# A change to a kernel

A Trainium2 kernel in raw Bass. Each change is traced through the code before it is run; then its result is given, and at the end why.

## The inputs

From the reference program:

~~~python
kernel_name = 'mk_decoder_preln_d1_seqx_r8_20c5a9'
~~~

The reference program's inputs, by name, type and shape:

~~~text
x: float32 [8, 128, 128]
ctx_1024: float32 [8, 128, 128]
L0_attn_Wq: float32 [128, 128]
L0_attn_Wk: float32 [128, 128]
L0_attn_Wv: float32 [128, 128]
L0_attn_Wo: float32 [128, 128]
L0_attn_log_c: float32 []
L0_attn_log_beta: float32 []
L0_xattn_igate_kernel: float32 [384, 4]
L0_xattn_igate_bias: float32 [4]
L0_xattn_fgate_kernel: float32 [384, 4]
L0_xattn_fgate_bias: float32 [4]
L0_xattn_outnorm_scale: float32 [128]
L0_ffn_router_w: float32 [8, 128]
L0_ffn_gate_w: float32 [8, 128, 256]
L0_ffn_gate_b: float32 [8, 256]
L0_ffn_up_w: float32 [8, 128, 256]
L0_ffn_up_b: float32 [8, 256]
L0_ffn_down_w: float32 [8, 256, 128]
L0_ffn_down_b: float32 [8, 128]
~~~

## The kernel

This version passes the check below. Parts that the changes do not touch are left out, as marked.

~~~python
import numpy as np
import concourse.bass as bass
from concourse import mybir
from contextlib import ExitStack
B, S, D = 8, 128, 128
NT = B * S
H, DH = 16, 8
XH, XD = 4, 32
E, F, FC = 8, 256, 2
CB = 4
NCH = B // CB
CT = CB * S
PB = 2
NP = B // PB
PT_ = PB * S
AFTER = {13: [("front", 0)], 14: [("front", 1)], 15: [("front", 2)], 16: [("front", 3)], 17: [("front", 4)],
         18: [("rows", 0)], 19: [("rows", 1)]}
HALF = S // 2
NU = 2 * B
UW = 768
SLOTS = 8
LN_EPS, ATT_EPS, HEAD_EPS = 1e-5, 1e-8, 1e-6
FAR = 1e30
C_ID = 0
C_BLK = 128
C_CM = 256
C_NSEL = 320
C_COL = C_NSEL + XH
(K_ONE, K_C, K_G1, K_G2, K_M3, K_M36, K_EPS, K_SEPS, K_R8, K_HALF, K_1, K_HEPS, K_EPSB) = range(13)
C_IOTA = C_COL + 16
C_TOT = C_IOTA + CB * E
B_ID = 0
B_SEL = 128
B_SEL2 = B_SEL + 8
B_MASK = B_SEL2 + 2 * S
B_SLOT = B_MASK + S
B_TOT = B_SLOT + 4
LN_SHIFT = float(np.exp(2 * (0.693 - 0.25)))
def constants():
# ... lines 40 to 61 left out
    c[:, C_IOTA:] = np.tile(np.arange(E), CB)[None, :]
# ... lines 63 to 74 left out
def head_rows():
    p = np.arange(128)
    return (8 * (p // 32 % 2) + 2 * (p % 4) + p // 64) * DH + p // 4 % DH
def stack_rows():
    r = np.zeros((128, 4, PT_), np.float32)
    row = np.arange(128)
    r[(row // DH % SLOTS == 6) & (row % DH >= 3) & (row % DH < 6)] = 1.0
    return r.astype(mybir.dt.np(mybir.dt.bfloat16))
def decoder_layer(nc, x, ctx, ctx_t, wq_t, wk_t, wv_t, wo_t, log_c, log_beta, ig_k, ig_b, fg_k, fg_b,
# ... lines 84 to 87 left out
    ALU, ACT, AX = mybir.AluOpType, mybir.ActivationFunctionType, mybir.AxisListType
    es = ExitStack()
    with es:
        def sb(name, shape, dt=fp32):
            return es.enter_context(nc.sbuf_tensor(name, shape, dt))
        def over(old, shape, dt=fp32, at=0):
            n = int(np.prod(shape[1:]))
            axes = " ".join("abcd"[:len(shape) - 1])
            flat = old[0:shape[0], at:at + n]
            flat = flat if dt == fp32 else flat.bitcast(dt)
            return flat.rearrange(f"p ({axes}) -> p {axes}", **dict(zip("abcd", shape[1:])))
        def sem(name):
            return es.enter_context(nc.semaphore(name))
        q_dram = nc.dram_tensor("q_split", [NP, 4, SLOTS, DH, 4, PT_], bf16, kind="Internal").ap()
        k_dram = nc.dram_tensor("k_split", [NP, SLOTS, 2, 2, DH, 4, PT_], bf16, kind="Internal").ap()
        n_dram = nc.dram_tensor("n_split", [NP, 2, 2, DH, 4, PT_], bf16, kind="Internal").ap()
# ... lines 104 to 130 left out
        mv = sb("mv", [128, 2, CB, 2])
        rs = sb("rs", [128, 2, 5, CB])
# ... lines 133 to 190 left out
        hst = over(dist_mem, [128, 8, CB * XH], at=6 * NT + 640)
# ... lines 192 to 205 left out
        P1 = es.enter_context(nc.psum_tensor("P1", [128, 2, 512], fp32))
        P2 = es.enter_context(nc.psum_tensor("P2", [128, 2, 512], fp32))
        P3 = es.enter_context(nc.psum_tensor("P3", [128, 2, 512], fp32))
        PO = es.enter_context(nc.psum_tensor("PO", [128, 512], fp32))
        PM = es.enter_context(nc.psum_tensor("PM", [128, 512], fp32))
# ... lines 211 to 222 left out
        sm = {n: sem(n) for n in names}
# ... lines 224 to 228 left out
            def __init__(self, i, k):
                self.i, self.k = i, k
            def __add__(self, d):
                return At(self.i, self.k + d)
            def __sub__(self, d):
                return At(self.i, self.k - d)
            def there(self):
                return self.i is not None or 0 <= self.k < NU
            def n(self, more=0):
                v = self.k + more
                if self.i is None:
                    return v if v > 0 else None
                assert v > 0, "a wait on a register stays above zero"
                return self.i * 4 + v
            def batch(self, more=0):
                v = 2 * (self.k // 4) + (self.k % 2) + more
                if self.i is None:
                    return v
                assert v > 0, "a wait on a register stays above zero"
                return self.i * 2 + v
            def ends_batch(self):
                return self.k % 4 >= 2 and self.there()
        def wait(eng, name, n):
            if n is None or (isinstance(n, int) and n <= 0):
                return
            eng.wait_ge(sm[name], n)
        def pass_waits(eng):
            eng.sem_inc(sm["passed"], 1)
        def steps(eng, step, first, last, lo, hi, after):
            for s in range(first, lo):
                step(At(None, s))
            with eng.Fori(0, (hi - lo + 1) // 4) as i:
                for j in range(4):
                    step(At(i, lo + j))
            for s in range(hi + 1, NU + 5):
                if s <= last:
                    step(At(None, s))
                after(s)
        def linker(eng, name):
            count = [0]
            def link(ins):
                count[0] += 1
                ins.then_inc(sm[name], 1)
                eng.wait_ge(sm[name], count[0])
            return link
        NO = {(k, c): 2 * k + c for k in range(3) for c in range(NCH)}
        def chunk(t, c):
            return t[:, c * CB:(c + 1) * CB, :]
        def tok(t, c, b=None):
            return t[:, c * CT:(c + 1) * CT] if b is None else t[:, c * CT + b * S:c * CT + (b + 1) * S]
        def wide(t, *shape):
            return t.broadcast_to(list(shape))
        def load_stack(sp, bp, k):
            n = bass.ds(bp, 1)
            for j in range(2):
                r = slice(j * HALF, (j + 1) * HALF)
                q = q_dram[n, 2 * j + k].rearrange("a s d g (m t) -> (a s d) (g m) t", t=HALF)
                sp.dma_start(sq_[k][r, :, j, :], q).then_inc(stack_in[k], 16)
                sp.dma_start(sk_[k][r, :, :], k_dram[n, :, j, k].rearrange("a s d g t -> (a s) d (g t)")).then_inc(stack_in[k], 16)
                last = slice(j * HALF + HALF - DH, (j + 1) * HALF)
                sp.dma_start(sn_[k][last, :, :], n_dram[n, j, k].rearrange("a d g t -> (a d) (g t)")).then_inc(stack_in[k], 16)
        def load_values(sp, bp, k):
            sp.dma_start(v_st[k][:, :, :], vab[:, bass.ds(bp * PB, PB), k, :]).then_inc(sm[f"v{k}_in"], 16)
        def front_banks(c):
            return (P1[:, 0, :], P1[:, 1, :]) if c == 0 else (P3[:, 0, :], P3[:, 1, :])
        def exp_bank(m):
            return (P1 if m < CB else P3)[:, m % 2, :]
        def cross_bank(m):
            return (PO, PM)[m % 2][:, :] if m < CB else P1[:, m % 2, :]
        def back_banks(c):
            return (PM[:, :], PO[:, :]) if c == 0 else (P3[:, 0, :], P3[:, 1, :])
        @block.sync
        def _(sp):
# ... lines 302 to 324 left out
            sp.wait_ge(sm["stack0"], 32)
            for c in range(NCH):
                sp.wait_ge(sm["split_done"], c + 1)
                sp.wait_ge(sm["low_done"], 2 * c + 2)
# ... lines 329 to 354 left out
            def next_stack(bp, k):
                sp.wait_ge(sm["d2_full"], bp * 4 + (2 * k - 2))
                sp.wait_ge(sm["n1_full"], bp * 4 + (2 * k - 2))
                load_stack(sp, bp, k)
            def next_values(bp, k):
                sp.wait_ge(sm["pv_done"], bp * 4 + (2 * k - 2))
                load_values(sp, bp, k)
            for k in range(2):
                next_stack(1, k)
            with sp.Fori(2, NP) as bp:
                for k in range(2):
                    next_stack(bp, k)
                    next_values(bp - 1, k)
            for k in range(2):
                next_values(NP - 1, k)
            for c in range(NCH):
                sp.wait_ge(sm["y_done"], E * (c + 1))
                sp.dma_start(out.rearrange("b s d -> s b d")[:, c * CB:(c + 1) * CB, :],
                             chunk(acc, c)).then_inc(sm["out_done"], 16)
            sp.wait_ge(sm["out_done"], 16 * NCH)
        @block.gpsimd
        def _(pool):
            link = linker(pool, "chain_p")
            pool.memset(eps_col[:, :], LN_EPS)
            pool.memset(wg_raw[:, :, :], 0.0).then_inc(sm["init_done"], 1)
            link(pool.memset(vab[:, :, :, :], 0.0))
# ... lines 381 to 388 left out
            pool.wait_ge(sm["cb_in"], 16)
            for c in range(NCH):
                pool.tensor_copy(split[c][:, 0, 7, :], cb[:, B_SLOT:B_SLOT + 1].to_broadcast([128, CT]))
                pool.tensor_copy(split[c][:, 1, 6, :], cb[:, B_SLOT + 1:B_SLOT + 2].to_broadcast([128, CT]))
            for c in range(NCH):
                for s in range(2):
                    pool.wait_ge(sm["split_c"], 2 * c + s + 1)
# ... lines 396 to 399 left out
            def step(s):
                g = s - 1
                if g.there():
                    wait(pool, "dist_done", g.n(1))
                    for i in range(2):
# ... lines 405 to 407 left out
                        cm = cf[:, C_CM:C_CM + HALF].unsqueeze(1).broadcast_to([128, 2, HALF])
                        pool.tensor_tensor(wideq, wideq, cm, ALU.add)
                        last = pool.tensor_tensor(near, near, cm, ALU.add)
                    last.then_inc(sm["causal_done"], 1)
                g = s + 1
                if g.there():
                    wait(pool, "e2_done", g.n(1))
                    wait(pool, "dist_done", g.n(-1))
                    pass_waits(pool)
                    pool.tensor_scalar(m_gt[:, g.k % 2, :], e2[:, g.k % 2, :], 4.0 - ATT_EPS, None,
                                       ALU.is_gt).then_inc(sm["gt_done"], 1)
            def zeros(s):
                if s == 5:
                    for n in range(NP):
                        pool.wait_ge(stored[n], 96)
                    pool.memset(arow[:, :], 0.0)
                    pool.memset(w1_mem[:, :], 0.0)
                    pool.memset(xblk[0][:, :, :, :], 0.0).then_inc(sm["xblk0"], 1)
            for s in range(-1, 7):
                step(At(None, s))
                zeros(s)
            with pool.Fori(0, 2) as i:
                for j in range(4):
                    step(At(i, 7 + j))
            for s in range(15, NU + 1):
                step(At(None, s))
            pool.memset(xblk[1][:, :, :, :], 0.0).then_inc(sm["xblk0"], 1)
            pool.wait_ge(sm["ctx_in"], 32)
            pool.tensor_copy(ctx1[:, :, :, 0:XD], ctx_sb[:, :, :].rearrange("p b (h d) -> p b h d", h=XH)).then_inc(sm["par_a"], 1)
            pool.wait_ge(sm["exp_in"], 48)
            def prepare(z, e, slot):
                w = wgu[:, bass.ds(e, 1), :, :].rearrange("p a g f -> p (a g f)")
                hi = whi[:, slot].rearrange("p g f -> p (g f)")
                lo = wlo[:, slot].rearrange("p g f -> p (g f)")
                if not isinstance(z, int) or z >= 2:
                    pool.wait_ge(sm["gu_full"], z * 2 - 2)
                pool.tensor_copy(hi, w).then_inc(sm["whi_done"], 1)
                pool.wait_ge(sm["whi_done"], z + 1)
                pass_waits(pool)
                pool.tensor_tensor(lo, w, hi, ALU.subtract).then_inc(sm["w_ready"], 1)
            prepare(0, 0, 0)
            prepare(1, 1, 1)
            with pool.Fori(1, E // 2) as i:
                for j in range(2):
                    prepare(i * 2 + j, i * 2 + j, j)
            with pool.Fori(0, E // 2) as i:
                for j in range(2):
                    prepare(i * 2 + (E + j), i * 2 + j, j)
        @block.scalar
        def _(act):
            link = linker(act, "chain_a")
            A = act.activation
            act.preload_act_table_set("natural_log_exp_and_others")
            def parameters():
                act.wait_ge(sm["cf_in"], 16)
                act.wait_ge(sm["par_in"], 32)
                link(A(par_w[:, 0, :], par[:, :], ACT.Abs))
                link(A(par_w[:, 1, :], par_w[:, 0, :], ACT.Exp, scale=-1.0))
                A(par_w[:, 2, :], par_w[:, 1, :], ACT.Ln, bias=col(K_1)).then_inc(sm["par_ln"], 1)
            def rstd_start(n, var, eps, done, before, store):
                act.wait_ge(sm[before], n)
                link(A(store[0], var, ACT.Ln, bias=eps))
                A(store[1], store[0], ACT.Exp, scale=-0.5).then_inc(sm[done], 1)
            def norm_rstd(n):
                wait(act, "xn_done", CB * (n - 1))
                rstd_start(CB * (n + 1), mv[:, n % 2, :, 1], eps_col[:, :], "r0_done", "mv_done",
                           (rs[:, n % 2, 0, :], rs[:, n % 2, 1, :]))
            def evacuate_xT(n, src, dst):
                act.wait_ge(sm["tr_full"], n + 1)
                A(dst, src, ACT.Copy).then_inc(sm["xT_done"], 1)
            act.wait_ge(sm["init_done"], 1)
            norm_rstd(NO[0, 0])
            parameters()
            evacuate_xT(NO[0, 0], PM[:, :], tok(xT, 0))
            norm_rstd(NO[0, 1])
            for c in range(NCH):
                wait(act, "split_b", 2 * c)
                wait(act, "nrm_full", 2 * c)
                for s in range(2):
                    act.wait_ge(sm["qk_full"], 2 * c + s + 1)
                    sign = 1.0 if s == 0 else -2.0
                    A(split[c][:, s, 0:3, :] if s == 0 else split[c][:, s, 1:6:2, :],
                      P1[:, s, :].unsqueeze(1).broadcast_to([128, 3, CT]), ACT.Copy, scale=sign)
                    A(qkf[:, s, :], P1[:, s, :], ACT.Copy, scale=sign).then_inc(sm["qkf_done"], 1)
                    A(qk_sq[:, s, :], P1[:, s, :], ACT.Square).then_inc(sm["sq_done"], 1)
                if c == 0:
                    evacuate_xT(NO[0, 1], PM[:, :], tok(xT, 1))
                act.wait_ge(sm["v_full"], c + 1)
                act.wait_ge(sm["init_done"], 2)
# ... lines 497 to 510 left out
                for s in range(2):
                    act.wait_ge(sm["nrm_full"], 2 * c + s + 1)
                    bias = {} if s == 0 else {"bias": col(K_C)}
                    A(u0[:, s, :], P2[:, s, :], ACT.Identity, scale=coef[:, :], **bias)
                    A(wn[:, s, :], P2[:, s, :], ACT.Identity, scale=coef[:, :], **bias).then_inc(sm["wn_done"], 1)
            def step(s):
                u, t = s + 1, s - 3
                p = u.k % 2
                ps1, ps2 = (P[:, :, 0:384] for P in (P1, P2))
                def row(t, w=None):
                    r = t[:, :] if w is None else t[:, w, :]
                    return r.rearrange("p (i n) -> p i n", i=2)
                if u.there():
# ... lines 524 to 560 left out
            def front(c, k):
                n = NO[1, c]
                if k == 0:
                    norm_rstd(n)
                if k == 2:
                    act.wait_ge(sm["tr_full"], n + 1)
                    A(tok(xT, c), front_banks(c)[0], ACT.Copy).then_inc(sm["xT_done"], 1)
                if k == (2 if c == 0 else 5):
                    act.wait_ge(sm["xblk0"], c + 1)
                    for h in range(XH):
# ... lines 571 to 586 left out
            def rows(m):
                act.wait_ge(sm["ex_full"], m + 1)
                wait(act, "cT_done", m - 1)
                for h in range(XH):
                    last = A(dT[:, m % 2, h, :], exp_bank(m)[:, h * S:(h + 1) * S], ACT.Exp,
                             bias=aT[:, m // CB, m % CB, h:h + 1])
                last.then_inc(sm["dT_done"], 1)
            def back(c, k):
                n = NO[2, c]
                if k == 0:
                    act.wait_ge(sm["hc_done"], c + 1)
                    A(hq[:, :, :], hc[:, :, :], ACT.Square).then_inc(sm["hq_done"], 1)
                if k == 1:
                    rstd_start(c + 1, hst[:, 2, :], col(K_HEPS), "hr_done", "hvar_done", (hst[:, 3, :], hst[:, 4, :]))
                if k == 2:
                    norm_rstd(n)
                if k == 4:
                    evacuate_xT(n, back_banks(c)[0], tok(x3T, c))
                    act.wait_ge(sm["xT_done"], n + 1)
                    A(tok(xhi, c), tok(x3T, c), ACT.Copy).then_inc(sm["xhi_done"], 1)
                if k == 5:
                    act.wait_ge(sm["re_done"], c + 1)
                    A(rt[:, 2, :, :], rt[:, 1, :, :], ACT.Exp).then_inc(sm["rexp_done"], 1)
                if k == 6:
                    act.wait_ge(sm["wT_full"], c + 1)
                    wait(act, "bias_full", c)
                    A(wtsT[:, :], back_banks(c)[0][0:E, :], ACT.Copy).then_inc(sm["wT_done"], 1)
            def silu(z, e):
                for f in range(FC):
                    n = z * 2 + (f + 1)
                    act.wait_ge(sm["gu_full"], n)
                    wait(act, "h_done", n - 2)
                    P = (P1, P2)[f]
                    pass_waits(act)
                    A(sil[:, f, :], P[:, 0, :], ACT.Silu,
                      bias=gub[:, 0, bass.ds(e * FC + f, 1)]).then_inc(sm["sil_done"], 1)
            def after(s):
                for stage, k in AFTER.get(s, ()):
                    front(0, k) if stage == "front" else rows(k)
            steps(act, step, -1, NU + 4, 5, 12, after)
            front(1, 0)
            rows(2)
            front(1, 2)
            rows(3)
            front(1, 3)
            front(1, 5)
            back(0, 0)
            back(0, 1)
            front(1, 4)
            rows(4)
            back(0, 2)
            rows(5)
            rows(6)
            back(0, 4)
            rows(7)
            back(0, 5)
            for z in range(E):
                silu(z, z)
                for k in {0: (6,), 1: (0,), 2: (1,), 3: (2,), 5: (4,), 6: (5,), 7: (6,)}.get(z, ()):
                    back(0 if z == 0 else 1, k)
            with act.Fori(0, E) as e:
                silu(e + E, e)
        @block.vector
        def _(dve):
            link = linker(dve, "chain_d")
            V = dve
            V.memset(sq_[0][:, :, :, :], 0.0)
            V.memset(sq_[1][:, :, :, :], 0.0).then_inc(sm["zeroed"], 1)
            def parameters():
                dve.wait_ge(sm["par_in"], 32)
                dve.wait_ge(sm["cf_in"], 16)
                link(V.tensor_scalar(par_w[:, 3, :], par[:, :], 0.0, None, ALU.max))
                dve.wait_ge(sm["par_ln"], 1)
                link(V.tensor_tensor(par_w[:, 3, :], par_w[:, 3, :], par_w[:, 2, :], ALU.add))
                V.tensor_scalar(nbeta[:, :], par_w[:, 3, 1:2], 0.5, -0.25, ALU.add, ALU.mult)
                V.scalar_tensor_tensor(coef[:, :], par_w[:, 3, 0:1], col(K_C), col(K_ONE), ALU.mult,
                                       ALU.add).then_inc(sm["coef_done"], 1)
            def refine(var, eps, r0, t, r):
                link(V.tensor_tensor(t, r0, r0, ALU.mult))
                link(V.scalar_tensor_tensor(t, var, eps, t, ALU.add, ALU.mult))
                link(V.tensor_scalar(t, t, -0.5, 1.5, ALU.mult, ALU.add))
                link(V.tensor_tensor(r, r0, t, ALU.mult))
            def norm_stats(n, src, c):
                p = n % 2
                for b in range(CB):
                    last = V.bn_stats(bst[:, p, b, :], src[:, c * CB + b, :])
                link(last)
                for b in range(CB):
                    V.bn_aggr(mv[:, p, b, :], bst[:, p, b, :]).then_inc(sm["mv_done"], 1)
            def norm_rows(n, src, c):
                p = n % 2
                dve.wait_ge(sm["r0_done"], n + 1)
                refine(mv[:, p, :, 1], LN_EPS, rs[:, p, 1, :], rs[:, p, 2, :], rs[:, p, 4, :])
                wait(dve, "tr_full", n)
                for b in range(CB):
                    V.tensor_scalar(xn[:, b, :], src[:, c * CB + b, :], mv[:, p, b, 0:1], rs[:, p, 4, b:b + 1],
                                    ALU.subtract, ALU.mult).then_inc(sm["xn_done"], 1)
            for c in range(NCH):
                dve.wait_ge(x_in[c], 16)
                norm_stats(NO[0, c], x_sb, c)
                norm_rows(NO[0, c], x_sb, c)
                if c == 0:
                    parameters()
            for c in range(NCH):
                for s in range(2):
                    sp_ = split[c][:, s]
                    first = sp_[:, s, :]
                    mid = sp_[:, 3:5, :] if s == 0 else sp_[:, 2:5:2, :]
                    dve.wait_ge(sm["qkf_done"], 2 * c + s + 1)
                    wait(dve, "low_done", 2 * c)
                    V.tensor_tensor(r1[:, s, :], qkf[:, s, :], first, ALU.subtract).then_inc(sm["split_b"], 1)
                    dve.wait_ge(sm["split_b"], 2 * c + s + 1)
                    V.tensor_copy(mid, r1[:, s, :].unsqueeze(1).broadcast_to([128, 2, CT])).then_inc(sm["split_c"], 1)
                for s in range(2):
                    dve.wait_ge(sm["wn_done"], 2 * c + s + 1)
                    link(V.scalar_tensor_tensor(w1[:, s, :], u0[:, s, :], col(K_G1), wn[:, s, :], ALU.mult, ALU.add))
                    link(V.tensor_copy(u1[:, s, :], w1[:, s, :]))
                    dst = split[c][:, 0, 6, :] if s == 0 else ksl[:, :]
                    link(V.scalar_tensor_tensor(dst, u1[:, s, :], col(K_G2), w1[:, s, :], ALU.mult, ALU.add))
                V.tensor_scalar(split[c][:, 1, 7, :], ksl[:, :], col(K_M3), None, ALU.mult)
                V.tensor_scalar(nsl[:, c, :], ksl[:, :], col(K_M36), None, ALU.mult).then_inc(sm["split_done"], 1)
            def step(s):
                def row(t, w):
                    return t[:, w, :].rearrange("p (i n) -> p i n", i=2)
# ... lines 711 to 720 left out
                if s.there():
# ... lines 722 to 724 left out
                    wait(dve, "dist_done", s.n(-1))
                    V.scalar_tensor_tensor(row(da, p), row(l1, p), 2.0, n1, ALU.mult, ALU.add).then_inc(sm["da_done"], 1)
                    wait(dve, "ge_done", s.n(1))
                    wait(dve, "wt_done", s.n(1))
# ... lines 729 to 733 left out
                if s.there():
                    wait(dve, "sel_done", s.n(1))
                    wait(dve, "lp_done", s.n(-1))
                    V.scalar_tensor_tensor(prod[:, p, :], e2[:, p, :], ATT_EPS, wt[:, p, :], ALU.add,
                                           ALU.mult).then_inc(sm["prod_done"], 1)
                if low.there():
                    wait(dve, "causal_done", low.n(1))
# ... lines 741 to 746 left out
                if t.ends_batch():
                    dve.wait_ge(sm["o_rec_done"], t.batch(1))
                    V.tensor_tensor(o_n[:, bl, :, :], o_sb[:, :, 0:DH],
                                    o_rec[:, :].unsqueeze(2).broadcast_to([128, H, DH]), ALU.mult).then_inc(sm["o_done"], 1)
                if low.there():
                    wait(dve, "nm0_done", low.n(1))
# ... lines 753 to 755 left out
                if t.ends_batch():
                    dve.wait_ge(sm["wo_full"], t.batch(1))
                    b = bass.ds(t.batch(1) - 1, 1)
                    V.tensor_tensor(x1[:, b, :].rearrange("p a d -> p (a d)"), PM[:, 0:128],
                                    x_sb[:, b, :].rearrange("p a d -> p (a d)"), ALU.add).then_inc(sm["x1_done"], 1)
                if near.there():
                    wait(dve, "e2_done", near.n(1))
                    wait(dve, "sel_done", near.n(-1))
                    V.tensor_scalar(m_ge[:, near.k % 2, :], e2[:, near.k % 2, :], ATT_EPS, 0.01, ALU.add,
                                    ALU.is_ge).then_inc(sm["ge_done"], 1)
                if low.there():
# ... lines 767 to 779 left out
            def front(c, k):
                n = NO[1, c]
                if k == 0:
                    if c == 0:
                        dve.wait_ge(sm["misc_in"], 160)
                        link(V.tensor_copy(wg[:, 0, :], wg_raw[:, 0, :]))
                        V.tensor_tensor(wg[:, 1, :], wg_raw[:, 1, :], wg_raw[:, 2, :], ALU.add).then_inc(sm["wg_done"], 1)
                    dve.wait_ge(sm["x1_done"], CB * (c + 1))
                    norm_stats(n, x1, c)
                if k == 1:
                    norm_rows(n, x1, c)
                if k == 3:
                    fr = slice(32, 36)
                    dve.wait_ge(sm["abs_done"], c + 1)
                    link(V.tensor_scalar(frow[fr, 1, :], front_banks(c)[1][fr, :], gb[fr, :], 0.0, ALU.add, ALU.min))
                    dve.wait_ge(sm["l1p_done"], c + 1)
                    link(V.tensor_tensor(lf[:, :], frow[fr, 1, :], frow[fr, 0, :], ALU.subtract))
                    for b in range(CB):
                        cols = slice(b * S, (b + 1) * S)
                        last = V.tensor_tensor_scan(cs[:, cols], col(K_1, slice(0, 4)).to_broadcast([4, S]), lf[:, cols], 0.0, ALU.mult, ALU.add)
                    link(last)
                if k == (3 if c == 0 else 5):
                    wait(dve, "rT_full", c)
                    dve.wait_ge(sm["xblk0"], 1)
                    link(V.scalar_tensor_tensor(arow[0:4, :], front_banks(c)[1][0:4, :], gb[0:4, :], cs[:, :], ALU.add, ALU.subtract))
                    for b in range(CB):
                        cols = slice(b * S, (b + 1) * S)
                        last = V.tensor_tensor_scan(runmax[c][:, cols], arow[0:4, cols], arow[0:4, cols], -3e38, ALU.max, ALU.max)
                    link(last)
                    V.tensor_tensor(arow[32:36, :], cs[:, :], runmax[c][:, :], ALU.add).then_inc(sm["a_done"], 1)
            def rows(m):
                dve.wait_ge(sm["qk2_full"], m + 1)
                dve.wait_ge(sm["dT_done"], m + 1)
                wait(dve, "hh_full", m - 1)
                V.scalar_tensor_tensor(cT[:, m % 2].rearrange("p h s -> p (h s)"), P2[:, m % 2, :], XD ** -0.5,
                                       dT[:, m % 2].rearrange("p h s -> p (h s)"), ALU.mult,
                                       ALU.mult).then_inc(sm["cT_done"], 1)
            def outs(m):
                dve.wait_ge(sm["hh_full"], m + 1)
                V.tensor_copy(hs[:, m % CB, :, :],
                              cross_bank(m)[:, 0:132].rearrange("p (h n) -> p h n", h=XH)).then_inc(sm["hs_done"], 1)
            def back(c, k):
                n = NO[2, c]
                full = [128, CB * XH, XD]
                if k == 0:
                    dve.wait_ge(sm["hs_done"], CB * (c + 1))
                    dve.wait_ge(sm["enm_done"], c + 1)
                    hall = hs[:, :, :, :].rearrange("p b h n -> p (b h) n")
                    enm_ = enm[:, c, :, :].rearrange("p b h -> p (b h)")
                    link(V.scalar_tensor_tensor(hden[:, 0, :], hall[:, :, XD], -1.0, enm_, ALU.mult, ALU.max))
                    link(V.tensor_tensor(hden[:, 0, :], hden[:, 0, :], hall[:, :, XD], ALU.max))
                    link(V.tensor_scalar(hden[:, 1, :], hden[:, 0, :], 1e-6, None, ALU.add))
                    link(V.reciprocal(hden[:, 2, :], hden[:, 1, :]))
                    link(V.tensor_tensor(hn[:, :, :], hall[:, :, 0:XD], hden[:, 2, :].unsqueeze(2).broadcast_to(full), ALU.mult))
                    link(V.tensor_reduce(hst[:, 0, :], hn[:, :, :], AX.X, ALU.add))
                    link(V.tensor_scalar(hst[:, 1, :], hst[:, 0, :], 1.0 / XD, None, ALU.mult))
                    V.tensor_tensor(hc[:, :, :], hn[:, :, :], hst[:, 1, :].unsqueeze(2).broadcast_to(full), ALU.subtract).then_inc(sm["hc_done"], 1)
                if k == 1:
                    dve.wait_ge(sm["hq_done"], c + 1)
                    link(V.tensor_reduce(hst[:, 5, :], hq[:, :, :], AX.X, ALU.add))
                    V.tensor_scalar(hst[:, 2, :], hst[:, 5, :], 1.0 / XD, None, ALU.mult).then_inc(sm["hvar_done"], 1)
                if k == 2:
                    dve.wait_ge(sm["hr_done"], c + 1)
                    refine(hst[:, 2, :], HEAD_EPS, hst[:, 4, :], hst[:, 6, :], hst[:, 7, :])
                    link(V.tensor_tensor(hn[:, :, :], hc[:, :, :], hst[:, 7, :].unsqueeze(2).broadcast_to(full), ALU.mult))
                    hb = hn[:, :, :].rearrange("p (b h) n -> p b (h n)", b=CB)
                    link(V.tensor_tensor(hb, hb, scale_row[:, :].unsqueeze(1).broadcast_to([128, CB, D]), ALU.mult))
                    link(V.tensor_tensor(chunk(x2, c), chunk(x1, c), hb, ALU.add))
                    norm_stats(n, x2, c)
                if k == 3:
                    norm_rows(n, x2, c)
                if k == 4:
                    dve.wait_ge(sm["xhi_done"], c + 1)
                    V.tensor_tensor(tok(xlo, c), tok(x3T, c), tok(xhi, c), ALU.subtract).then_inc(sm["xhl_done"], 1)
                if k == 5:
                    dve.wait_ge(sm["lg_full"], c + 1)
                    V.tensor_copy(lg[:, :, :], back_banks(c)[1][:, 0:CB * E].rearrange("p (b e) -> p b e", b=CB)).then_inc(sm["lg_done"], 1)
                    dve.wait_ge(sm["lg_done"], c + 1)
                    for b in range(CB):
                        last = V.max(top[:, b, :], lg[:, b, :])
                    link(last)
                    for b in range(CB):
                        V.max_index(topi[:, b, :], top[:, b, :], lg[:, b, :])
                    all_ = [128, CB, E]
                    link(V.tensor_tensor(rt[:, 1, :, :], lg[:, :, :], top[:, :, 0:1].broadcast_to(all_), ALU.subtract))
                    V.tensor_copy(rt[:, 0, :, 0:2], topi[:, :, 0:2]).then_inc(sm["re_done"], 1)
                    dve.wait_ge(sm["re_done"], c + 1)
                    iota = cf[:, C_IOTA:C_IOTA + CB * E].rearrange("p (b e) -> p b e", b=CB)
                    V.tensor_tensor(rt[:, 3, :, :], iota, rt[:, 0, :, 0:1].broadcast_to(all_), ALU.is_equal)
                    link(V.tensor_tensor(rt[:, 4, :, :], iota, rt[:, 0, :, 1:2].broadcast_to(all_), ALU.is_equal))
                    link(V.tensor_tensor(rt[:, 3, :, :], rt[:, 3, :, :], rt[:, 4, :, :], ALU.add))
                    dve.wait_ge(sm["rexp_done"], c + 1)
                    link(V.tensor_tensor(rt[:, 4, :, :], rt[:, 2, :, :], rt[:, 3, :, :], ALU.mult))
                    V.tensor_reduce(rsum[:, 0, :], rt[:, 2, :, :], AX.X, ALU.add)
                    link(V.tensor_reduce(rsum[:, 1, :], rt[:, 4, :, :], AX.X, ALU.add))
                    link(V.scalar_tensor_tensor(rsum[:, 2, :], rsum[:, 0, :], 1e-9, rsum[:, 1, :], ALU.mult, ALU.add))
                    link(V.reciprocal(rsum[:, 3, :], rsum[:, 2, :]))
                    V.tensor_tensor(chunk(wts, c), rt[:, 4, :, :], rsum[:, 3, :].unsqueeze(2).broadcast_to(all_), ALU.mult).then_inc(sm["wts_done"], 1)
                if k == 7:
                    dve.wait_ge(sm["bias_full"], c + 1)
                    V.tensor_tensor(chunk(acc, c), chunk(x2, c), back_banks(c)[1].rearrange("p (b d) -> p b d", b=CB),
                                    ALU.add).then_inc(sm["acc_done"], 1)
            def hidden(z, e, slot):
                for f in range(FC):
                    dve.wait_ge(sm["sil_done"], z * 2 + (f + 1))
                    if not isinstance(z, int) or z >= 2:
                        dve.wait_ge(sm["y_full"], z - 1)
                    V.scalar_tensor_tensor(hT[:, 2 * slot + f, :], (P1, P2)[f][:, 1, :],
                                           gub[:, 1, bass.ds(e * FC + f, 1)], sil[:, f, :], ALU.add,
                                           ALU.mult).then_inc(sm["h_done"], 1)
            def weigh(z, e, c, slot):
                dve.wait_ge(sm["y_full"], z + 1)
                if not isinstance(z, int) or z >= 1:
                    dve.wait_ge(sm["y_done"], z)
                P = (PO, PM)[slot]
                for b in range(CB):
                    t = c * CB + b
                    last = V.scalar_tensor_tensor(acc[:, t, :], P[:, b * D:(b + 1) * D], wts[:, t, bass.ds(e, 1)],
                                                  acc[:, t, :], ALU.mult, ALU.add)
                last.then_inc(sm["y_done"], 1)
            def after(s):
                for stage, k in AFTER.get(s, ()):
                    front(0, k) if stage == "front" else rows(k)
            steps(dve, step, -1, NU + 4, 5, 12, after)
            front(1, 0)
            outs(0)
            rows(2)
            front(1, 1)
            outs(1)
            rows(3)
            outs(2)
            outs(3)
            back(0, 0)
            front(1, 3)
            back(0, 1)
            front(1, 5)
            rows(4)
            back(0, 2)
            rows(5)
            outs(4)
            back(0, 3)
            rows(6)
            outs(5)
            rows(7)
            outs(6)
            back(0, 4)
            outs(7)
            back(0, 5)
            for z in range(E + 1):
                hidden(z, z % E, z % 2)
                if z == 0:
                    back(0, 7)
                else:
                    weigh(z - 1, z - 1, 0, (z - 1) % 2)
                for k in {0: (0,), 1: (1,), 2: (2,), 3: (3,), 5: (4,), 6: (5,), 8: (7,)}.get(z, ()):
                    back(1, k)
            dve.wait_ge(sm["acc_done"], NCH)
            with dve.Fori(0, E // 2 - 1) as i:
                for j in range(2):
                    hidden(i * 2 + (E + 1 + j), i * 2 + (1 + j), (1 + j) % 2)
                    weigh(i * 2 + (E + j), i * 2 + j, 1, j)
            hidden(2 * E - 1, E - 1, 1)
            weigh(2 * E - 2, E - 2, 1, 0)
            weigh(2 * E - 1, E - 1, 1, 1)
        @block.tensor
        def _(pe):
            def mm(out_, lhsT, rhs, start=True, stop=True, **more):
                return nc.tensor.matmul(out_, lhsT, rhs, start=start, stop=stop, **more)
            def transpose_rows(n, P):
                pe.wait_ge(sm["xn_done"], CB * (n + 1))
                for b in range(CB):
                    last = mm(P[:, b * S:(b + 1) * S], xn[:, b, :], ident, is_transpose=True)
                last.then_inc(sm["tr_full"], 1)
            pe.wait_ge(sm["cf_in"], 16)
            pe.wait_ge(sm["wqkv_in"], 48)
            others = wv_sb[:, :].rearrange("p (m q n) -> p m q n", m=4, q=2)[:, :, 1, :]
            for c in range(NCH):
                if c == 0:
                    transpose_rows(NO[0, 0], PM)
                pe.wait_ge(sm["xT_done"], NO[0, c] + 1)
                for s, w in enumerate((wq_sb, wk_sb)):
                    wait(pe, "sq_done", 2 * c)
                    mm(P1[:, s, :], w[:, :], tok(xT, c)).then_inc(sm["qk_full"], 1)
                if c == 0:
                    transpose_rows(NO[0, 1], PM)
                wait(pe, "v_done", c)
                for b in range(CB):
                    mm(P3[:, 0, b * S:(b + 1) * S], tok(xT, c, b), wv_sb[:, :])
                for b in range(CB):
                    last = mm(P3[HALF:128, 1, b * 64:(b + 1) * 64], tok(xT, c, b)[:, 0:HALF], others)
# ... lines 970 to 974 left out
            def scores(u, P, right, done):
                k, bl = u.k % 4 // 2, u.k % 2
                keys = bl * S
                for g in range(4):
                    i, j = g // 2, g % 2
                    q = [sq_[k][:, (g * PB + bl) * 2 + m].rearrange("p h t -> p (h t)") for m in range(2)]
                    mm(P[:, i, j * S:(j + 1) * S], q[1], right[k][:, g, keys:keys + S])
                    last = mm(P[:, i, 2 * S + j * HALF:2 * S + (j + 1) * HALF], q[0], right[k][:, g, keys:keys + HALF])
                last.then_inc(sm[done], 1)
            def pair_count(u, each):
                m = (u.k // 4 + 1) * each
                return m if u.i is None else u.i * each + m
            def step(s):
                u = s + 1
# ... lines 989 to 1007 left out
                if t.there():
# ... lines 1009 to 1014 left out
                    elif v == 3:
                        o = t.batch()
                    else:
                        o = None
                    if o is not None:
                        wait(pe, "o_copied", o)
                    out_ = PO[:, bl * 144:(bl + 1) * 144]
                    for i in range(2):
# ... lines 1023 to 1028 left out
                        for h in range(2):
                            w = pT[:, t.k % 2, i * 384 + 2 * S + h * HALF:i * 384 + 2 * S + (h + 1) * HALF]
                            first = 2 * (4 * k + 2 * i) + h
                            dst = out_[0:HALF, first * 9:first * 9 + 36].rearrange("p (q n) -> p q n", n=18)[:, :, 0:9] \
                                if first * 9 + 36 <= 144 else None
                            if dst is None:
                                dst = out_[0:HALF, (first - 1) * 9:(first - 1) * 9 + 36].rearrange(
                                    "p (q n) -> p q n", n=18)[:, :, 9:18]
# ... lines 1037 to 1049 left out
                if t.there():
                    wait(pe, "shift_done", t.n(1))
                    wait(pe, "pT_done", t.n())
                    for i in range(2):
                        for q in range(3):
# ... lines 1055 to 1058 left out
                            pick = cb[:, at:at + 1].to_broadcast([128, S]) if q < 2 \
                                else cb[:, B_SEL2 + i * S:B_SEL2 + (i + 1) * S]
                            last = mm(P3[:, i, cols], pick, shift[:, :], start=False)
                    last.then_inc(sm["t_full"], 1)
# ... lines 1063 to 1075 left out
            def front(c, k):
                if k == 1:
                    pe.wait_ge(sm["e2_done"] if c == 0 else sm["pT_done"], NU)
                    transpose_rows(NO[1, c], front_banks(c)[0])
                if k == 2:
                    pe.wait_ge(sm["ctx_in"], 32)
                    pe.wait_ge(sm["wg_done"], 1)
                    pe.wait_ge(sm["xT_done"], NO[1, c] + 1)
                    G = front_banks(c)[1]
                    mm(G[0:36, :], wg[:, 0, :], tok(xT, c), stop=False)
# ... lines 1086 to 1092 left out
            def rows(m):
                c, b = m // CB, m % CB
                if b == 0:
                    pe.wait_ge(sm["aT_done"], c + 1)
                    pe.wait_ge(sm["sel_done"], NU)
                if m % CB >= 2:
                    pe.wait_ge(sm["dT_done"], m - 1)
                for h in range(XH):
                    mm(exp_bank(m)[:, h * S:(h + 1) * S], ident_b, cb[:, B_MASK:B_MASK + S], stop=False)
                    pick = cf[:, C_NSEL + h:C_NSEL + h + 1].to_broadcast([128, S])
                    last = mm(exp_bank(m)[:, h * S:(h + 1) * S], pick, runmax_all[c][:, b * S:(b + 1) * S],
                              start=False)
                last.then_inc(sm["ex_full"], 1)
                wait(pe, "cT_done", m - 1)
                mm(P2[:, m % 2, :], tok(ctxT, c, b), xblk[c][:, b].rearrange("p h s -> p (h s)")).then_inc(sm["qk2_full"], 1)
            def outs(m):
                if m == 0:
                    pe.wait_ge(sm["par_a"], 1)
                    pe.wait_ge(sm["o_copied"], B)
                    pe.wait_ge(sm["x1_done"], B)
                if m == CB:
                    pe.wait_ge(sm["dT_done"], CB)
                pe.wait_ge(sm["cT_done"], m + 1)
                if m % CB >= 2:
                    pe.wait_ge(sm["hs_done"], m - 1)
                for h in range(XH):
                    last = mm(cross_bank(m)[:, h * 33:(h + 1) * 33], cT[:, m % 2, h, :], ctx1[:, m, h, :])
                last.then_inc(sm["hh_full"], 1)
            def back(c, k):
                T, U = back_banks(c)
                if k == 3:
                    pe.wait_ge(sm["hs_done"] if c == 0 else sm["dT_done"], CB if c == 0 else B)
                    transpose_rows(NO[2, c], T)
                if k == 4:
                    pe.wait_ge(sm["xT_done"], NO[2, c] + 1)
                    for b in range(CB):
                        last = mm(U[:, b * E:(b + 1) * E], tok(x3T, c, b), rw[:, :])
                    last.then_inc(sm["lg_full"], 1)
                if k == 6:
                    pe.wait_ge(sm["wts_done"], c + 1)
                    for b in range(CB):
                        last = mm(T[0:E, b * S:(b + 1) * S], wts[:, c * CB + b, :], ident, is_transpose=True)
                    last.then_inc(sm["wT_full"], 1)
                if k == 7:
                    pe.wait_ge(sm["lg_done"], c + 1)
                    pe.wait_ge(sm["wT_done"], c + 1)
                    for b in range(CB):
                        last = mm(U[:, b * D:(b + 1) * D], wtsT[:, b * S:(b + 1) * S], db[:, :])
                    last.then_inc(sm["bias_full"], 1)
            def gate_up(z, c, slot):
                pe.wait_ge(sm["w_ready"], z + 1)
                if isinstance(z, int) and z == 0:
                    pe.wait_ge(sm["exp_in"], 48)
                    pe.wait_ge(sm["hs_done"], B)
                if isinstance(z, int) and z == c * E:
                    pe.wait_ge(sm["xhl_done"], c + 1)
                for f in range(FC):
                    wait(pe, "h_done", z * 2 + (f - 1))
                    P = (P1, P2)[f]
                    for g in range(2):
                        cols = slice(f * 128, (f + 1) * 128)
                        mm(P[:, g, :], whi[:, slot, g, cols], tok(xhi, c), stop=False)
                        mm(P[:, g, :], whi[:, slot, g, cols], tok(xlo, c), start=False, stop=False)
                        last = mm(P[:, g, :], wlo[:, slot, g, cols], tok(xhi, c), start=False)
                    last.then_inc(sm["gu_full"], 1)
            def down(z, e, slot):
                pe.wait_ge(sm["h_done"], z * 2 + 2)
                if isinstance(z, int) and z == 0:
                    pe.wait_ge(sm["acc_done"], 1)
                if not isinstance(z, int) or z >= 2:
                    pe.wait_ge(sm["y_done"], z - 1)
                P = (PO, PM)[slot]
                for b in range(CB):
                    for f in range(FC):
                        last = mm(P[:, b * D:(b + 1) * D], hT[:, 2 * slot + f, b * S:(b + 1) * S],
                                  wd[:, bass.ds(e * FC + f, 1), :].rearrange("p a d -> p (a d)"),
                                  start=(f == 0), stop=(f == FC - 1))
                last.then_inc(sm["y_full"], 1)
            def after(s):
                for stage, k in AFTER.get(s, ()):
                    front(0, k) if stage == "front" else rows(k)
            steps(pe, step, -2, NU + 4, 5, 12, after)
            outs(0)
            rows(2)
            outs(1)
            rows(3)
            front(1, 1)
            outs(2)
            front(1, 2)
            outs(3)
            front(1, 4)
            rows(4)
            rows(5)
            outs(4)
            rows(6)
            outs(5)
            back(0, 3)
            rows(7)
            outs(6)
            back(0, 4)
            outs(7)
            for z in range(E + 1):
                gate_up(z, z // E, z % 2)
                if z == 0:
                    back(0, 6)
                    back(0, 7)
                else:
                    down(z - 1, z - 1, (z - 1) % 2)
                for k in {4: (3,), 5: (4,), 7: (6,), 8: (7,)}.get(z, ()):
                    back(1, k)
            with pe.Fori(0, E // 2 - 1) as i:
                for j in range(2):
                    gate_up(i * 2 + (E + 1 + j), 1, (1 + j) % 2)
                    down(i * 2 + (E + j), i * 2 + j, j)
            gate_up(2 * E - 1, 1, 1)
            down(2 * E - 2, E - 2, 0)
            down(2 * E - 1, E - 1, 1)
def kernel(**inputs):
    import concourse.bacc as bacc
    from concourse.bass_utils import run_bass_kernel_spmd as run
    a = {n: np.asarray(v) for n, v in inputs.items()}
    att = lambda n: np.ascontiguousarray(a["L0_attn_" + n].T)
    const_f, const_b = constants()
    by_unit = lambda t: np.ascontiguousarray(t.reshape(E, FC, 128).transpose(2, 0, 1).reshape(128, E * FC))
    arrays = {
        "x": a["x"], "ctx": a["ctx_1024"],
        "ctx_t": np.ascontiguousarray(a["ctx_1024"].transpose(2, 0, 1).reshape(D, NT)),
        "wq_t": np.ascontiguousarray(att("Wq")[:, head_rows()]), "wk_t": np.ascontiguousarray(att("Wk")[:, head_rows()]),
        "wv_t": att("Wv"), "wo_t": att("Wo"),
        "log_c": a["L0_attn_log_c"].reshape(1, 1), "log_beta": a["L0_attn_log_beta"].reshape(1, 1),
        "ig_k": a["L0_xattn_igate_kernel"], "ig_b": a["L0_xattn_igate_bias"].reshape(XH, 1),
        "fg_k": a["L0_xattn_fgate_kernel"], "fg_b": a["L0_xattn_fgate_bias"].reshape(XH, 1),
        "norm_scale": a["L0_xattn_outnorm_scale"].reshape(1, D),
        "router_t": np.ascontiguousarray(a["L0_ffn_router_w"].T),
        "gate_w": a["L0_ffn_gate_w"], "gate_b": by_unit(a["L0_ffn_gate_b"]),
        "up_w": a["L0_ffn_up_w"], "up_b": by_unit(a["L0_ffn_up_b"]),
        "down_w": a["L0_ffn_down_w"], "down_b": a["L0_ffn_down_b"],
        "const_f": const_f, "const_b": const_b, "stack_init": stack_rows(),
    }
    nc = bacc.Bacc("TRN2", target_bir_lowering=False, num_devices=1)
    args = [nc.dram_tensor(n, v.shape, mybir.dt.from_np(v.dtype), kind="ExternalInput").ap() for n, v in arrays.items()]
    out = nc.dram_tensor("out", (B, S, D), mybir.dt.float32, kind="ExternalOutput").ap()
    decoder_layer(nc, *args, out)
    r = run(nc, [arrays], core_ids=[0])
    return r.results[0]["out"]
~~~

## The check

Each version is built for the chip and then run in the instruction-level simulator with its race detector on. The run must end, and the outputs must be finite and agree with the reference within bounds. A version can fail by a data race, a semaphore race, a deadlock, NaN or inf, wrong values, a read of memory that it has not written, or a refusal by the build. The simulator fills memory that was never written with NaN and refuses most reads of bytes that still belong to an earlier tile.

## Change 1, to the kernel above

~~~diff
--- before.py
+++ after.py
@@ -640,11 +640,11 @@
             back(0, 4)
             rows(7)
             back(0, 5)
-            for z in range(E):
-                silu(z, z)
-                for k in {0: (6,), 1: (0,), 2: (1,), 3: (2,), 5: (4,), 6: (5,), 7: (6,)}.get(z, ()):
+            for z in range(E + 2):
+                silu(z, z % E)
+                for k in {0: (6,), 1: (0,), 4: (4,), 5: (5,), 6: (6,)}.get(z, ()):
                     back(0 if z == 0 else 1, k)
-            with act.Fori(0, E) as e:
+            with act.Fori(2, E) as e:
                 silu(e + E, e)
         @block.vector
         def _(dve):
@@ -666,6 +666,13 @@
                 link(V.scalar_tensor_tensor(t, var, eps, t, ALU.add, ALU.mult))
                 link(V.tensor_scalar(t, t, -0.5, 1.5, ALU.mult, ALU.add))
                 link(V.tensor_tensor(r, r0, t, ALU.mult))
+            def inverse_root(var, eps, t, r):
+                i32 = mybir.dt.int32
+                link(V.tensor_scalar(t, var, eps, None, ALU.add))
+                link(V.tensor_scalar(r.bitcast(i32), t.bitcast(i32), 1, None, ALU.logical_shift_right))
+                link(V.tensor_scalar(r.bitcast(i32), r.bitcast(i32), -1, 0x5F3759DF, ALU.mult, ALU.add))
+                for _ in range(3):
+                    refine(var, eps, r, t, r)
             def norm_stats(n, src, c):
                 p = n % 2
                 for b in range(CB):
@@ -675,8 +682,12 @@
                     V.bn_aggr(mv[:, p, b, :], bst[:, p, b, :]).then_inc(sm["mv_done"], 1)
             def norm_rows(n, src, c):
                 p = n % 2
-                dve.wait_ge(sm["r0_done"], n + 1)
-                refine(mv[:, p, :, 1], LN_EPS, rs[:, p, 1, :], rs[:, p, 2, :], rs[:, p, 4, :])
+                if n == NO[2, 1]:
+                    dve.wait_ge(sm["mv_done"], CB * (n + 1))
+                    inverse_root(mv[:, p, :, 1], LN_EPS, rs[:, p, 2, :], rs[:, p, 4, :])
+                else:
+                    dve.wait_ge(sm["r0_done"], n + 1)
+                    refine(mv[:, p, :, 1], LN_EPS, rs[:, p, 1, :], rs[:, p, 2, :], rs[:, p, 4, :])
                 wait(dve, "tr_full", n)
                 for b in range(CB):
                     V.tensor_scalar(xn[:, b, :], src[:, c * CB + b, :], mv[:, p, b, 0:1], rs[:, p, 4, b:b + 1],
@@ -839,8 +850,12 @@
                     link(V.tensor_reduce(hst[:, 5, :], hq[:, :, :], AX.X, ALU.add))
                     V.tensor_scalar(hst[:, 2, :], hst[:, 5, :], 1.0 / XD, None, ALU.mult).then_inc(sm["hvar_done"], 1)
                 if k == 2:
-                    dve.wait_ge(sm["hr_done"], c + 1)
-                    refine(hst[:, 2, :], HEAD_EPS, hst[:, 4, :], hst[:, 6, :], hst[:, 7, :])
+                    if c == 0:
+                        dve.wait_ge(sm["hr_done"], c + 1)
+                        refine(hst[:, 2, :], HEAD_EPS, hst[:, 4, :], hst[:, 6, :], hst[:, 7, :])
+                    else:
+                        dve.wait_ge(sm["hvar_done"], c + 1)
+                        inverse_root(hst[:, 2, :], HEAD_EPS, hst[:, 6, :], hst[:, 7, :])
                     link(V.tensor_tensor(hn[:, :, :], hc[:, :, :], hst[:, 7, :].unsqueeze(2).broadcast_to(full), ALU.mult))
                     hb = hn[:, :, :].rearrange("p (b h) n -> p b (h n)", b=CB)
                     link(V.tensor_tensor(hb, hb, scale_row[:, :].unsqueeze(1).broadcast_to([128, CB, D]), ALU.mult))
@@ -891,6 +906,8 @@
                 dve.wait_ge(sm["y_full"], z + 1)
                 if not isinstance(z, int) or z >= 1:
                     dve.wait_ge(sm["y_done"], z)
+                if isinstance(z, int) and z == c * E:
+                    dve.wait_ge(sm["acc_done"], c + 1)
                 P = (PO, PM)[slot]
                 for b in range(CB):
                     t = c * CB + b
@@ -925,21 +942,18 @@
             back(0, 4)
             outs(7)
             back(0, 5)
-            for z in range(E + 1):
+            for z in range(E + 2):
                 hidden(z, z % E, z % 2)
                 if z == 0:
                     back(0, 7)
                 else:
-                    weigh(z - 1, z - 1, 0, (z - 1) % 2)
-                for k in {0: (0,), 1: (1,), 2: (2,), 3: (3,), 5: (4,), 6: (5,), 8: (7,)}.get(z, ()):
+                    weigh(z - 1, (z - 1) % E, (z - 1) // E, (z - 1) % 2)
+                for k in {0: (0,), 1: (1,), 2: (2,), 3: (3,), 4: (4,), 5: (5,), 7: (7,)}.get(z, ()):
                     back(1, k)
-            dve.wait_ge(sm["acc_done"], NCH)
-            with dve.Fori(0, E // 2 - 1) as i:
+            with dve.Fori(0, (E - 2) // 2) as i:
                 for j in range(2):
-                    hidden(i * 2 + (E + 1 + j), i * 2 + (1 + j), (1 + j) % 2)
-                    weigh(i * 2 + (E + j), i * 2 + j, 1, j)
-            hidden(2 * E - 1, E - 1, 1)
-            weigh(2 * E - 2, E - 2, 1, 0)
+                    hidden(i * 2 + (E + 2 + j), i * 2 + (2 + j), j)
+                    weigh(i * 2 + (E + 1 + j), i * 2 + (1 + j), 1, (1 + j) % 2)
             weigh(2 * E - 1, E - 1, 1, 1)
         @block.tensor
         def _(pe):
@@ -1191,21 +1205,19 @@
             outs(6)
             back(0, 4)
             outs(7)
-            for z in range(E + 1):
+            for z in range(E + 2):
                 gate_up(z, z // E, z % 2)
                 if z == 0:
                     back(0, 6)
                     back(0, 7)
                 else:
-                    down(z - 1, z - 1, (z - 1) % 2)
-                for k in {4: (3,), 5: (4,), 7: (6,), 8: (7,)}.get(z, ()):
+                    down(z - 1, (z - 1) % E, (z - 1) % 2)
+                for k in {4: (3,4), 6: (6,), 7: (7,)}.get(z, ()):
                     back(1, k)
-            with pe.Fori(0, E // 2 - 1) as i:
+            with pe.Fori(0, (E - 2) // 2) as i:
                 for j in range(2):
-                    gate_up(i * 2 + (E + 1 + j), 1, (1 + j) % 2)
-                    down(i * 2 + (E + j), i * 2 + j, j)
-            gate_up(2 * E - 1, 1, 1)
-            down(2 * E - 2, E - 2, 0)
+                    gate_up(i * 2 + (E + 2 + j), 1, j)
+                    down(i * 2 + (E + 1 + j), i * 2 + (1 + j), (1 + j) % 2)
             down(2 * E - 1, E - 1, 1)
 def kernel(**inputs):
     import concourse.bacc as bacc
~~~

### Trace

1. The hunks, in diff order.
 - Act: the unrolled loop runs `range(E + 2)`. `back(1,1)` and `back(1,2)` disappear; `back(1,4..6)` move to z = 4, 5, 6; `Fori(2, E)` follows.
 - DVE: new `inverse_root`, with int32 views of `t` and `r`.
 - DVE `norm_rows`: n = `NO[2,1]` = 5 waits on `mv_done` and uses `rs[:,1,2]`, `rs[:,1,4]`.
 - DVE `back(1,2)`: waits on `hvar_done` and uses `hst` rows 6 and 7.
 - DVE `weigh`: new `acc_done` wait at z = 0 and z = 8.
 - DVE driver: ten unrolled trips, with `back(1,4)`, `(1,5)`, `(1,7)` at z = 4, 5, 7, then a loop of three.
 - PE driver: ten unrolled trips, with `back(1,3)` and `(1,4)` at z = 4, `(1,6)` at 6, `(1,7)` at 7, then a loop of three. Banks are P3[:,0], P3[:,1], P1, P2, PO, PM.

2. Act counts. Unrolled z = 0..9 uses e = z % 8, then e = 2..7 gives z = 10..15. Sixteen `silu` calls, each once. `sil_done` reaches 32, as before.

3. The removed Act work: `norm_rstd(5)` and the c = 1 `rstd_start` into `hst[:,3]`, `hst[:,4]`. Does anyone still wait for their increments? `r0_done` now ends at 5; the largest printed wait is `n + 1` with n = 4, which is 5. `hr_done` ends at 1, and its wait is kept only under `c == 0`. `act.wait_ge(sm["hq_done"]...)` is not involved: `back(1,0)` on Act remains at z = 1. No printed waiter is orphaned.

4. Arithmetic of `inverse_root`. `t = var + eps` is positive fp32. The shift by 1 acts on int32 views, a logical op, and the Trainium skill says raw-bit mode passes bits unconverted and an immediate is a raw 32-bit pattern. `1` is a Python int on an int32 operand; whether the builder writes it as an integer is builder behaviour, and nothing printed suggests otherwise.

5. The next line is `ALU.mult, ALU.add` by -1 and 0x5F3759DF on int32. Does fp32 arithmetic destroy it? The Trainium skill states the ALU is fp32 and integers are exact only below 2^24. Here the values are about 5e8 and 1.6e9, so each rounding is at most about 64 units, or 64 / 2^23 ≈ 8e-6 of relative change in the seed. The result is near 1.07e9, inside int32. The seed error is about 3.4 percent, and Newton gives about 1.7e-3, then 5e-6, then fp32 rounding. Three `refine` calls suffice.

6. In-place use: `refine(var, eps, r, t, r)`. Lines: t = r·r; t = (var + eps)·t; t = -0.5t + 1.5; r = r·t. `r0` and `r` are the same bytes with the same pattern, read and written element for element. Each instruction is in `link`, so DVE waits on `chain_d` before the next. The initial write of `t` precedes the shift, and `r` is written before it is read. The views are of equal width, all in SBUF. The overwritten `t` is not needed again, since `refine` takes `var` and `eps` anew.

7. Producers of `var`. For n = 5, `bn_aggr(...).then_inc(sm["mv_done"], 1)` runs four times per norm, six norms: 24. The wait is `CB * (n + 1)` = 24, reachable only when all four of norm 5 have completed. For the head, `hvar_done` gets its second increment from the write of `hst[:,2,:]` in `back(1,1)`, and the wait is 2. Both are same-engine producers with a semaphore wait, which the skill names as one remedy for a stale read-after-write.

8. Write hazards there. `mv[:,1]` was last read on Act by `norm_rstd(3)`, before `r0_done` 4, which DVE waited for in `norm_rows(3)`. `rs[:,1,2]` and `rs[:,1,4]` are written by DVE only; the readers of row 4 were the norm 3 `xn` writes, whose `xn_done` PE saw before `tr_full` 4, waited for since. `hst` rows 6 and 7 are DVE-only. `hst[:,2]` for c = 1 is rewritten after `hr_done` 1 was waited for in `back(0,2)`. `xn` for n = 5 still waits `tr_full` 5.

9. Orders on the three engines, looking for a cycle. First trips: DVE z = 0 does `hidden(0)`, `back(0,7)`, `back(1,0)` (`hc_done` 2). Act z = 1 does `silu(1)`, then `hq_done` 2. DVE z = 1 does `hidden(1)`, `weigh(0)`, then `back(1,1)` waiting `hq_done` 2. `silu(1)` needs `gate_up(1)` only, which needs `h_done` 2. Open.

10. DVE z = 3 ends with `norm_rows(5)`, giving `xn_done` 24. It needs `weigh(2)`, hence `down(2)` at PE z = 3. PE z = 4: `gate_up(4)`, `down(3)` (`h_done` 8, `y_done` 2), then `back(1,3)` waits `dT_done` 8 and `xn_done` 24, giving `tr_full` 6.

11. PE then blocks in `back(1,4)` on `xT_done` 6. Could Act be waiting on PE? Act z = 4 needs `gu_full` 10, already issued by `gate_up(4)`, and `h_done` 8; then `evacuate_xT` waits `tr_full` 6, already issued. It gives `xT_done` 6 and `xhi_done` 2. DVE z = 4 needs `sil_done` 10, `y_full` 3, then `y_full` 4 from `down(3)`, then `xhi_done` 2. No cycle.

12. z = 5: DVE `hidden(5)`, `weigh(4)` (`down(4)` at PE z = 5), `lg_full` 2 from PE z = 4, `re_done` 2; Act after `silu(5)` gives `rexp_done` 2; DVE gives `wts_done` 2. PE z = 6: `gate_up(6)`, `down(5)` (`h_done` 12, `y_done` 4), then `wts_done` 2, `wT_full` 2. Act z = 6 has `wT_full` 2 and `bias_full` 1, giving `wT_done` 2. PE z = 7: `bias_full` 2 after `down(6)`; DVE z = 7 meets it after `weigh(6)`. All forward.

13. P3 banks. Transposes into P3[:,0] wait `dT_done` 8, the last Exp read of exp banks. Logits go into P3[:,1] under the same wait. `back(1,6)` rewrites P3[:,0] after PE itself waited `xT_done` 6. `back(1,7)` rewrites P3[:,1] after `lg_done` 2 and `wT_done` 2. P1 and P2 belong to `gate_up`, PO and PM to `down`. No shared bank.

14. Boundary between chunks. `gate_up(8, 1, 0)` waits `xhl_done` 2, from DVE z = 4. `weigh(8, 0, 1, 0)` at DVE z = 9 waits `y_full` 9, `y_done` 8, and `acc_done` 2 from DVE z = 7. So the `acc` read follows its write even though the old `dve.wait_ge(sm["acc_done"], NCH)` is gone. Chunk 1 of `wts` reaches DVE through `wts_done`, PE, Act, and `bias_full` 2. `weigh(0)` waits `acc_done` 1 from `back(0,7)`.

15. Loops. DVE i = 0: `hidden(10, 2, 0)`, `weigh(9, 1, 1, 1)`, `hidden(11, 3, 1)`, `weigh(10, 2, 1, 0)`. Last, i = 2: `hidden(14)`, `weigh(13)`, `hidden(15)`, `weigh(14)`; then `weigh(15, 7, 1, 1)`. PE i = 0: `gate_up(10, 1, 0)`, `down(9, 1, 1)`; i = 2 ends at `gate_up(15)`, `down(14)`; then `down(15)`. Slots equal z % 2 throughout, and Pool's slot j agrees. Sync's waits for `y_done` 8 and 16 still match chunk completion.

16. Aliases of `acc`, `x3T` or `rt` set in left-out lines cannot be examined. The moved steps keep their semaphore predecessors, so no new unordered pair shows in the printed code.

17. Weighing. No fault stands. The riskiest new access is the int32 read of `t` and the seed it makes; steps 4 and 5 close it, with `link` ordering every stage and `refine` three times absorbing the rounding. Some doubt remains over how the shift immediate is encoded and over hidden aliases. The forecast is a pass.

Verdict before the run: it passes the check (chance of passing: 83 in 100).

### Result

The version passed the check.

## Why change 1 passed

A near version failed with a data race:

~~~text
RaceCondition: Single-core race (core 0)
READ(mv) without proper synchronization with prior op WRITE(mv) which is DVE instruction #446, but this READ is only synchronized with DVE instructions through #445.
Prior Instruction I-2077 : DVE BNStatsAggregate wait:S[chain_d]>=100 out=[dt.float32@mv_set+8:[[16, 128], [1, 2]]] in=[dt.float32@bst_set+24:[[48, 128], [1, 6]]]  update:S[mv_done]++1
[cut]
~~~

From that version to this one:

~~~diff
--- before.py
+++ after.py
@@ -684,4 +684,5 @@
                 p = n % 2
                 if n == NO[2, 1]:
+                    dve.wait_ge(sm["mv_done"], CB * (n + 1))
                     inverse_root(mv[:, p, :, 1], LN_EPS, rs[:, p, 2, :], rs[:, p, 4, :])
                 else:
~~~

The riskiest place is `norm_rows` for `NO[2, 1]`, which is 5. Before the change, its first use of `mv` came after `dve.wait_ge(sm["r0_done"], n + 1)`. Act raised `r0_done` only after waiting `mv_done` at `CB * (n + 1)`, so that one wait also covered the four `V.bn_aggr(...)` writes. The change removes Act's part for this norm, so DVE reads variances that it wrote itself in `back(1, 2)`, with no wait through Act.

Same engine does not mean ordered: the Trainium skill's VectorE page says the DRAIN does not make a same-engine read-after-write safe and that a semaphore is one remedy. `norm_stats` links only the `bn_stats`; the aggregates increment `mv_done`, not `chain_d`. The line that keeps it right is `dve.wait_ge(sm["mv_done"], CB * (n + 1))`, a wait for 24, the total of six norms of four.

The near version lacks exactly that line. Its message names a READ of `mv` not synchronised with the WRITE by DVE instruction #446, a `BNStatsAggregate` that updates `mv_done`, the read being ordered only through #445. The reading instruction is cut from the message; likely it is the first line of `inverse_root`, `t = var + eps`.

The head's twin, `dve.wait_ge(sm["hvar_done"], c + 1)`, does the same for `hst[:,2,:]`; removing it was not run.

The trace in hindsight. The forecast was right. Step 7 decided it: it pairs 24 `mv_done` increments with the wait for 24, and `hvar_done` 2 with the second variance. Step 17 ranks the int32 seed as the riskiest access; the near version shows that the `mv` read was at least as delicate, though step 7 had closed it.

One detail is false: step 3 quotes `act.wait_ge(sm["hq_done"]...)`, a line the code does not have; Act raises `hq_done` in `back` and DVE waits for it, so the step's conclusion stands. Step 4 leaned on a guess about how the builder encodes the shift immediate; the pass settles that for the simulator, not for the chip. Step 16's doubt about aliases in left-out lines is settled only as far as the race detector saw none.

To carry over. When a change takes another engine out of a chain, check whether the dropped wait also ordered a VectorE write before a VectorE read, and whether a direct wait on the writer's own semaphore replaces it, counted to the last writer.
